# A change to a kernel

A Trainium2 kernel in raw Bass. Each change is traced through the code before it is run; then its result is given, and at the end why.

## The inputs

The reference program's inputs, by name, type and shape:

~~~text
L0_attn_hidden_states: float32 [1, 2048, 128]
L0_attn_w_attn: float32 [128, 384]
L0_attn_b_attn: float32 [384]
L0_attn_w_proj: float32 [128, 128]
L0_attn_b_proj: float32 [128]
L0_ffn_w_gate: float32 [352, 128]
L0_ffn_w_up: float32 [352, 128]
L0_ffn_w_down: float32 [128, 352]
~~~

## The kernel

This version passes the check below. Parts that the changes do not touch are left out, as marked.

~~~python
from contextlib import ExitStack
import concourse.bass as bass
from concourse import mybir
F32 = mybir.dt.float32
BF16 = mybir.dt.bfloat16
I32 = mybir.dt.int32
ALU = mybir.AluOpType
ACT = mybir.ActivationFunctionType
AX_X = mybir.AxisListType.X
P = 128
S, D = 2048, 128
NT = S // P
NH = 16
HD = D // NH
SCALE = float(HD) ** -0.5
GQ = 512
NG = S // GQ
# ... lines 18 to 30 stand in the diff
FFN_BANK = 3
WORK = 3
WORK_BANK = 4
OUT_BANK = 7
# ... lines 35 to 51 stand in the diff
POOL_NS, POOL_START = 1.95, 330
SILU_VEC, SILU_POOL = 3900, 3300
SLACK = 4000
def plan():
# ... lines 56 to 58 left out
    for u, (g, hq) in enumerate(units):
        for a in range(TPG):
            for j in range(4):
                for c in range(g, NG):
                    work = TPG - a if c == g else TPG
# ... lines 64 to 68 left out
    order, pair_vec = [], []
# ... lines 70 to 81 left out
        for (x0, y0), (x1, y1) in zip(corners, corners[1:]):
# ... lines 83 to 85 left out
    def some_maxes(goal):
        nonlocal i, ahead, vec_time, rows_at
        while i < len(maxes) and (ahead < goal or maxes[i][1] == 0):
            item, work = maxes[i]
            i += 1
            if item[0] == "parts":
                stages[0:0] = [("parts", item[1], k) for k in range(PARTS_STAGES)]
                continue
            if rows_at is not None and i >= rows_at[0]:
                order.append(rows_at[1])
                rows_at = None
            order.append(item)
            ahead += work
            vec_time += VEC_START + VEC_NS * P * work
            flush(False)
# ... lines 101 to 138 left out
    for n, w in enumerate(head_work):
        while len(at) < NT and passed >= FFN_AT + FFN_GAP * len(at):
            at.append(n)
# ... lines 142 to 158 stand in the diff
            done += head_work[n]
            order.append(("st", n))
# ... lines 161 to 193 left out
def build(nc, x, w_attn, b_attn, w_proj, b_proj, w_gate, w_up, w_down, out):
    units, steps, order, pair_vec = plan()
    max_items = [o for o in order if o[0] == "max"]
    max_no = {o: n for n, o in enumerate(max_items)}
# ... lines 198 to 210 left out
    def parts_of(u):
        g, hq = units[u]
        return g, hq, len(range(g, NG))
    with ExitStack() as ctx:
        def sb(name, shape, dt):
            return ctx.enter_context(nc.sbuf_tensor(name, shape, dt))
        def sem(name):
            return ctx.enter_context(nc.semaphore(name))
        psum = ctx.enter_context(nc.psum_tensor("psum", [P, 8, 512], F32))
        xin = sb("xin", [P, NT, D], F32)
# ... lines 221 to 228 stand in the diff
        dist = sb("dist", [P, S], F32)
        invd = sb("invd", [P, S // P + 1], F32)
        vaug = sb("vaug", [P, NT, VC * NH + 32 - VC], F32)
        xnT = sb("xnT", [P, S], F32)
# ... lines 233 to 238 left out
        wa = sb("wa", [P, 3 * D], F32)
# ... lines 240 to 242 left out
        wdT = sb("wdT", [P, 3, D], F32)
        bqk = sb("bqk", [P, 2], F32)
        brow = sb("brow", [1, 2 * D], F32)
# ... lines 246 to 251 stand in the diff
        amax = sb("amax", [P, NB], F32)
# ... lines 253 to 278 stand in the diff
        xn_ready = sem("xn_ready")
        xnT_psum = sem("xnT_psum")
        xnT_ready = sem("xnT_ready")
        qkv_psum = sem("qkv_psum")
        qk_f32 = sem("qk_f32")
        part1_ready = sem("part1_ready")
        rest1_ready = sem("rest1_ready")
# ... lines 286 to 301 stand in the diff
        wT_ready = sem("wT_ready")
        gu_psum = sem("gu_psum")
# ... lines 304 to 320 left out
        mT_ready = sem("mT_ready")
        mrow_loaded = [sem(f"mrow_loaded{i}") for i in range(2)]
# ... lines 323 to 336 left out
        def work_bank(n):
            return WORK_BANK + n % WORK
        def qkv_bank(ci):
            return 4 if ci == 0 else 0
        def score_bank(e):
            return e % SB
# ... lines 343 to 346 left out
        gate_psum = psum[:, FFN_BANK, 0:F]
        famax = psum[:, FFN_BANK, F:F + F // BLK]
# ... lines 349 to 380 stand in the diff
                sp.dma_start(xw[:, o:o + 2 * P].rearrange("p (t k) -> p t k", t=2),
                             w[0:2 * P, :].rearrange("(t p) k -> p t k", p=P)).then_inc(w_loaded, 16)
# ... lines 383 to 431 stand in the diff
                    sp.wait_ge(down_used, TPG * (o[1] + 1))
                    sp.dma_start(out_t[:, TPG * g:TPG * (g + 1), :],
                                 xin[:, TPG * g:TPG * (g + 1), :]).then_inc(stored, 16)
            sp.wait_ge(stored, 16 * NG)
# ... lines 436 to 493 stand in the diff
                if o[0] == "minor":
                    u = o[1]
# ... lines 496 to 503 left out
                if o[0] == "quant":
# ... lines 505 to 511 left out
                    g_.tensor_tensor(v.rearrange("p (a b) -> p a b", b=BLK), v.rearrange("p (a b) -> p a b", b=BLK),
                                     fsc[:].rearrange("p (a o) -> p a o", o=1).to_broadcast([P, F // BLK, BLK]),
                                     ALU.mult).then_inc(hq_ready, 1)
# ... lines 515 to 542 stand in the diff
                        ins = a_.activation(
                            vaug[:, TPG * c + a, 0:VC * NH].rearrange("p (h e) -> p h e", e=VC)[:, :, 0:HD],
# ... lines 545 to 550 stand in the diff
                    bank = work_bank(work_no[o])
                    if m < 2:
                        a_.activation((wgT, wuT)[m][:], psum[:, bank, 0:F], ACT.Identity).then_inc(wT_ready, 1)
# ... lines 554 to 557 left out
                if o[0] == "xqT":
                    c = o[1]
                    act.wait_ge(xqT_psum, c + 1)
                    a_.activation(xqT[:, GQ * c:GQ * (c + 1)], psum[:, work_bank(work_no[o]), :],
                                  ACT.Identity).then_inc(xqT_ready, 1)
# ... lines 563 to 569 stand in the diff
                    a_.activation(fbuf[:, 1], psum[:, work_bank(work_no[o]), 0:F], ACT.Identity).then_inc(up_copied, 1)
                if o[0] == "curve":
# ... lines 572 to 588 left out
                if o[0] == "st":
                    e = o[1]
                    p = e // 2
                    _, _, _, n = head(e)
# ... lines 593 to 598 stand in the diff
                    a_.activation(bank if pair_vec[p] else slot(p)[:, e % 2, 0:n], bank,
                                  ACT.Exp, scale=SCALE).then_inc(exp_done, 1)
                if o[0] == "rows":
                    u = o[1]
                    act.wait_ge(mT_psum, u + 1)
                    if u >= 2:
                        act.wait_ge(mrow_loaded[u % 2], 16 * PARTS * (u // 2))
# ... lines 606 to 611 stand in the diff
                    if g >= 1:
                        act.wait_ge(proj_psum, g)
                    a_.activation(attT, psum[:, work_bank(work_no[o]), :], ACT.Identity).then_inc(attT_ready, 1)
# ... lines 615 to 621 left out
        def _(vec):
            v_ = nc.vector
            count = [0]
            def seq(ins):
                count[0] += 1
                ins.then_inc(vec_seq, 1)
                vec.wait_ge(vec_seq, count[0])
# ... lines 629 to 682 stand in the diff
                    up, v, h = (fbuf[:, m] for m in range(1, 4))
                    c = up
                    fb = F // BLK
                    hb = h.rearrange("p (a b) -> p a b", b=BLK)
                    if k == 0:
                        vec.wait_ge(curve_ready, 2 * i + 2)
                        vec.wait_ge(up_copied, i + 1)
                        ins = v_.scalar_tensor_tensor(out=gate_psum, in0=v, scalar=1.0, in1=gate_psum,
# ... lines 691 to 693 left out
                    if k == 1:
                        ins = v_.scalar_tensor_tensor(out=gate_psum, in0=gate_psum, scalar=0.5, in1=h,
                                                      op0=ALU.mult, op1=ALU.mult)
                    if k == 2:
                        ins = v_.tensor_tensor(h, gate_psum, up, ALU.mult)
# ... lines 699 to 704 left out
                    if k == 6:
                        ins = v_.scalar_tensor_tensor(out=v.rearrange("p (a b) -> p a b", b=BLK), in0=hb,
# ... lines 707 to 721 left out
                if o[0] == "max":
                    _, u, a, j, c = o
# ... lines 724 to 729 left out
                if o[0] == "parts":
                    _, u, k = o
# ... lines 732 to 739 left out
                    else:
                        if u >= 2:
                            vec.wait_ge(mT_psum, u - 1)
                        v_.tensor_reduce(mpart[:, s, :, 0], mxp[:, s, :, 0:nc_].rearrange("p (a j) c -> p a j c", j=4),
                                         AX_X, ALU.max, negate=True).then_inc(mneg_ready, 1)
                if o[0] == "weigh" and pair_vec[o[1] // 2]:
                    e = o[1]
# ... lines 747 to 753 stand in the diff
                    v_.tensor_tensor(slot(p)[:, e % 2, 0:n], psum[:, score_bank(e), 0:n], weights(d, n),
                                     ALU.mult).then_inc(weighed_vec, 1)
                if o[0] == "norm":
                    u = o[1]
                    g, hq, _ = parts_of(u)
# ... lines 759 to 769 left out
                if o[0] == "add":
# ... lines 771 to 775 left out
                    projected = psum[:, work_bank(work_no[("project", o[1])]), :].rearrange("p (t d) -> p t d", d=D)
                    v_.tensor_tensor(res, projected, res,
                                     ALU.add).then_inc(fin_ready, 1)
# ... lines 779 to 792 stand in the diff
                kind, which = work_items[n - WORK][0:2]
                if kind == "max":
# ... lines 795 to 807 left out
                else:
                    pe.wait_ge(fin_ready, which + 1)
# ... lines 810 to 819 stand in the diff
                        mm(psum[:, bank + t, :], wa[:, D * t:D * (t + 1)], xnT[:, GQ * c:GQ * (c + 1)],
                           start=True, stop=True).then_inc(qkv_psum, 1)
# ... lines 822 to 829 left out
                if o[0] in ("wT", "xqT"):
                    i = o[1]
# ... lines 832 to 851 stand in the diff
                    t = TILES[i]
                    if i == 0:
# ... lines 854 to 868 left out
                if o[0] == "down":
# ... lines 870 to 873 left out
                    mm(down_out, ones[:], brow[:, D:2 * D], start=False, stop=True).then_inc(down_psum, 1)
                if o[0] == "max":
# ... lines 876 to 887 stand in the diff
                        pe.wait_ge(qk_f32, 2)
# ... lines 889 to 896 stand in the diff
                if o[0] == "rows":
# ... lines 898 to 901 left out
                    rows = psum[0:4 * PARTS, work_bank(w), 0:GQ // 2].bitcast(BF16)
# ... lines 903 to 906 left out
                if o[0] == "st":
                    e = o[1]
                    u, b, d, n = head(e)
                    g, hq, _ = parts_of(u)
# ... lines 911 to 915 left out
                    if b == NT - 1 and e % 4 == 0:
                        pe.wait_ge(mrow_loaded[u % 2], 16 * PARTS * (u // 2 + 1))
                    if e >= SB and pair_vec[(e - SB) // 2]:
# ... lines 919 to 926 stand in the diff
                    ins.then_inc(st_psum, 1)
                if o[0] == "pv":
                    _, u, b = o
                    g, hq, _ = parts_of(u)
# ... lines 931 to 941 left out
                if o[0] == "close":
                    u = o[1]
                    bank = work_bank(work_no[o])
# ... lines 945 to 950 left out
                if o[0] == "turn":
                    g = o[1]
                    bank = work_bank(work_no[o])
# ... lines 954 to 958 left out
                if o[0] == "project":
                    g = o[1]
                    bank = work_bank(work_no[o])
# ... lines 962 to 970 left out
def kernel(**inputs):
# ... lines 972 to 977 left out
    for name in _INS:
        a = _np.ascontiguousarray(inputs[name])
        arrays[f"in_{name}_dram"] = a
        args.append(nc.dram_tensor(f"in_{name}_dram", a.shape, _mybir.dt.from_np(a.dtype), kind="ExternalInput").ap())
# ... lines 982 to 988 left out
~~~

## The check

Each version is built for the chip and then run in the instruction-level simulator with its race detector on. The run must end, and the outputs must be finite and agree with the reference within bounds. A version can fail by a data race, a semaphore race, a deadlock, NaN or inf, wrong values, a read of memory that it has not written, or a refusal by the build. The simulator fills memory that was never written with NaN and refuses most reads of bytes that still belong to an earlier tile. The race detector takes semaphore waits and drains, with what follows from them, as order. Queue order serves between TensorE's matmuls and transposes, except in the row-tile case below; on another engine it does not order a compute instruction's write after an earlier compute instruction's read, whatever the distance. It also counts as data races, when nothing orders them, two engines on one PSUM bank and 32-partition quadrant, reads included; two matmuls from different row tiles of one tiling mode into one bank and quadrant; and two Pool instructions in which different Q7 cores both read or both write the same 16 partitions, the cores being counted from each operand's start partition. A wait on an engine's compute instruction covers its earlier compute instructions. Most reads of SBUF or PSUM bytes last written under another tensor's name are refused, padding included.

## Change 1, to the kernel above

~~~diff
--- before.py
+++ after.py
@@ -18,13 +18,14 @@
 TPG = GQ // P
 NQ = NH // 4
 PARTS = 3
-ROWS_PAD = 96
-MROW = ROWS_PAD
+MROW = PARTS * PARTS * HD
 F = 352
 BLK = 16
 FCH = [(0, 128), (128, 128), (256, 96)]
 XW = S + 6 * P + F
 NB = XW // BLK
+WHALF = (XW - S) // 2
+PIECES = [(S, WHALF), (S + WHALF, WHALF)] + [(S - GQ * (k + 1), GQ) for k in range(NG)]
 VC = HD + 1
 SLOTS = 8
 SB = 3
@@ -35,17 +36,16 @@
 LAG = 12
 NEG = -1e30
 EPS = 1e-5
-LIST = P * (S // P + 1)
 BELOW_TIE = 1.0 - 3 * 2.0 ** -23
 EXPONENT = 0x7F800000
 ROUND = 1.5 * 2.0 ** 22
 CHUNKS = [3, 2, 1, 0]
 GROUPS = [3, 1, 0, 2]
 TILES = [TPG * g + a for g in GROUPS for a in range(TPG)]
-FIRST_LEAD = 40 + 3 * 16
+UNIT0 = 40
+FIRST_LEAD = UNIT0 + 3 * 16
 SOON, SOON_MORE = 32, 24
 ROWS_LATER = 8
-BEFORE_TURNS = 18
 FFN_AT, FFN_GAP = 30, 125
 PARTS_STAGES, SILU_STAGES = 2, 9
 VEC_NS, VEC_START = 1.05, 70
@@ -142,17 +142,33 @@
         passed += w
     for tile, n in enumerate(at):
         late += [(n, ("gu", tile)), (n, ("curve", tile)), (n + 2, ("silu", tile))]
-    for ci in range(NG):
-        order.append(("qkv", ci))
-        for k in range(4):
-            if ci >= 2:
-                some_maxes(ahead + 1)
-            order.append(("split", 2 * ci + k // 2, k % 2))
-        if ci < 2:
-            order += [("fp4", k) for k in ((0, 1, 2), (3, 4))[ci]]
-    some_maxes(BEFORE_TURNS * TPG)
+    def project_chunk(ci):
+        order.extend([("xnT", ci), ("qkv", ci)])
+    def split_chunk(ci):
+        order.extend(("split", 2 * ci + t, k) for k in range(2) for t in range(2))
+    def take_maxes(work):
+        some_maxes(ahead + work)
+    order += [("ln", 0), ("inv",)]
+    project_chunk(0)
+    order.append(("ln", 1))
+    split_chunk(0)
+    project_chunk(1)
+    order.append(("ln", 2))
+    order.append(("dist",))
+    split_chunk(1)
+    project_chunk(2)
+    order.append(("ln", 3))
+    project_chunk(3)
+    take_maxes(UNIT0 / 2)
+    split_chunk(2)
+    take_maxes(UNIT0 / 2)
+    order.extend([("fp4", 0), ("fp4", 1)])
+    split_chunk(3)
+    take_maxes(UNIT0 / 2)
+    order.extend([("fp4", 2), ("fp4", 3)])
+    some_maxes(FIRST_LEAD)
+    order.extend([("fp4", 4), ("fp4", 5)])
     order += [("wT", m) for m in range(3)] + [("xqT", c) for c in range(NG)]
-    some_maxes(FIRST_LEAD)
     for n in range(len(head_work) + LAG + 28):
         now = n
         if n < len(head_work):
@@ -221,8 +237,6 @@
         xw = sb("xw", [P, XW], F32)
         ring = sb("ring", [P, SLOTS, 2, GQ], F32)
         ring_flat = ring[:].rearrange("p a b c -> p (a b c)")
-        qv = ring_flat[:, 0:XW]
-        qc = ring_flat[:, XW:2 * XW]
         kop = sb("kop", [P, NH, S], BF16)
         qop = sb("qop", [P, 2, NH, GQ], BF16)
         fbuf = xw[:, 0:4 * F].rearrange("p (k f) -> p k f", k=4)
@@ -246,6 +260,7 @@
         ones = sb("ones", [1, P], F32)
         identf = sb("identf", [P, P], F32)
         identb = sb("identb", [P, P], BF16)
+        flip = sb("flip", [P, P], F32)
         tri_q = sb("tri_q", [P, P], BF16)
         tri_k = sb("tri_k", [P, P], BF16)
         st1 = sb("st1", [P, 6, NT], F32)
@@ -253,26 +268,33 @@
         sc = sb("sc", [P, NB], F32)
         fsc = sb("fsc", [P, F // BLK], F32)
         qf = osb
-        ones3 = ring_flat[0:PARTS, 2 * SLOTS * GQ - GQ:2 * SLOTS * GQ]
-        qr = ring_flat[:, 2 * XW:2 * XW + 2 * GQ].rearrange("p (t n) -> p t n", t=2)
-        qpart = sb("qpart", [P, 2, PARTS, GQ], BF16)
+        qc = [sb(f"qc{i}", [P, WHALF], F32) for i in range(2)]
+        ones3 = qc[1][0:PARTS, 0:GQ]
+        sq = ring_flat[:, 0:GQ].rearrange("p (t d) -> p t d", d=D)
+        hankel = ring_flat[:, GQ:GQ + S]
+        qr = ring_flat[:, GQ + S:3 * GQ + S].rearrange("p (t n) -> p t n", t=2)
+        qpart = [sb("qpart", [P, 2, PARTS, GQ], BF16)[:],
+                 ring_flat[:, 2 * SLOTS * GQ - PARTS * GQ:2 * SLOTS * GQ].bitcast(BF16).rearrange(
+                     "p (t i n) -> p t i n", t=2, i=PARTS)]
         mxp = sb("mxp", [P, 2, TPG * 4, NG], F32)
         mneg = sb("mneg", [P, 2, TPG, 4], F32)
         mres = sb("mres", [P, 2, TPG, 4], F32)
         mpart = sb("mpart", [P, 2, TPG, PARTS, 4], BF16)
         mrow = sb("mrow", [4 * PARTS, 2, GQ], BF16)
         inv_dram = nc.dram_tensor("inv_dram", [P * (S // P + 1)], F32, kind="Internal").ap()
-        rows_dram = nc.dram_tensor("rows_dram", [P * LIST], F32, kind="Internal").ap()
-        parts_dram = nc.dram_tensor("parts_dram", [2, PARTS, P, S], BF16, kind="Internal").ap()
-        x_loaded = sem("x_loaded")
+        parts_dram = nc.dram_tensor("parts_dram", [2, NG, PARTS, HD, NH, GQ], BF16, kind="Internal").ap()
+        x_loaded = [sem(f"x_loaded{c}") for c in range(NG)]
+        wa_loaded = sem("wa_loaded")
         w_loaded = sem("w_loaded")
         zeroed = sem("zeroed")
+        hankel_loaded = sem("hankel_loaded")
+        dist_psum = sem("dist_psum")
+        dist_ready = sem("dist_ready")
         pool_seq = sem("pool_seq")
         consts_ready = sem("consts_ready")
         iota_ready = sem("iota_ready")
         inv_ready = sem("inv_ready")
         inv_stored = sem("inv_stored")
-        dist_loaded = sem("dist_loaded")
         vec_seq = sem("vec_seq")
         var_ready = sem("var_ready")
         std_ready = sem("std_ready")
@@ -286,16 +308,16 @@
         part2_ready = sem("part2_ready")
         part3_ready = sem("part3_ready")
         v_ready = sem("v_ready")
-        parts_stored = [sem(f"parts_stored{i}") for i in range(2)]
+        parts_stored = [sem(f"parts_stored{n}") for n in range(2 * NG)]
         ones_source = sem("ones_source")
-        k_zeroed = sem("k_zeroed")
-        q_zeroed = sem("q_zeroed")
         vones_ready = sem("vones_ready")
         kop_loaded = [sem(f"kop_loaded{c}") for c in range(NG)]
         qop_loaded = [sem(f"qop_loaded{c}") for c in range(NG)]
+        quad_loaded = sem("quad_loaded")
         ones_rows = sem("ones_rows")
         round_ready = sem("round_ready")
         xwq_ready = sem("xwq_ready")
+        fp4_seq = sem("fp4_seq")
         xqT_psum = sem("xqT_psum")
         xqT_ready = sem("xqT_ready")
         wT_psum = sem("wT_psum")
@@ -349,32 +371,29 @@
         down_out = psum[:, FFN_BANK, 0:D]
         x_t = x[0].rearrange("(t p) d -> p t d", p=P)
         out_t = out[0].rearrange("(t p) d -> p t d", p=P)
-        N_W = 10
-        def load_qop(sp, gi):
-            g = GROUPS[gi]
-            cols = slice(GQ * g, GQ * (g + 1))
-            if gi < 2:
-                sp.wait_ge(q_zeroed, gi + 1)
-            sp.wait_ge(parts_stored[0], 16 * (CHUNKS.index(g) + 1))
+        N_W = 6
+        def part(n, i):
+            return qpart[n // 2 % 2][:, n % 2, i]
+        def load_k(sp, c, h0, h1, signal):
             for i in range(PARTS):
-                for j in range(PARTS):
-                    r = HD * (PARTS * i + j)
-                    sp.dma_start(qop[r:r + HD, gi % 2, :, :],
-                                 parts_dram[0, i, :, cols].rearrange("(h d) n -> d h n", d=HD)
-                                 ).then_inc(qop_loaded[g], 16)
+                r = PARTS * HD * i
+                sp.dma_start(kop[r:r + PARTS * HD, h0:h1, GQ * c:GQ * (c + 1)],
+                             parts_dram[1, c, :, :, h0:h1].rearrange("j d h n -> (j d) h n")).then_inc(signal, 16)
+        def load_q(sp, gi, h0, h1, signal):
+            for i in range(PARTS):
+                r = PARTS * HD * i
+                part_i = parts_dram[0, GROUPS[gi], i:i + 1, :, h0:h1].rearrange("i d h n -> i d (h n)")
+                sp.dma_start(qop[r:r + PARTS * HD, gi % 2, h0:h1, :].rearrange("p h n -> p (h n)"),
+                             part_i.to_broadcast([PARTS, HD, (h1 - h0) * GQ])).then_inc(signal, 16)
         def slot(p):
             return ring[:, p % SLOTS]
         def weights(d, n):
             return dist[:, S - P - P * d:S - P - P * d + n]
         @block.sync
         def _(sp):
-            for c in range(NG):
-                sp.dma_start(xin[:, TPG * c:TPG * (c + 1), :], x_t[:, TPG * c:TPG * (c + 1), :]).then_inc(x_loaded, 16)
-            sp.dma_start(wa[:], w_attn).then_inc(w_loaded, 16)
-            sp.dma_start(bqk[:], b_attn[0:2 * D].rearrange("(t p) -> p t", p=P),
-                         allow_slow_non_contiguous=True).then_inc(w_loaded, 16)
-            sp.dma_start(brow[:, 0:D], b_attn[2 * D:3 * D].rearrange("(a n) -> a n", a=1)).then_inc(w_loaded, 16)
-            sp.dma_start(brow[:, D:2 * D], b_proj.rearrange("(a n) -> a n", a=1)).then_inc(w_loaded, 16)
+            for c in CHUNKS:
+                sp.dma_start(xin[:, TPG * c:TPG * (c + 1), :], x_t[:, TPG * c:TPG * (c + 1), :]
+                             ).then_inc(x_loaded[c], 16)
             sp.wait_ge(zeroed, 1)
             for m, w in enumerate((w_gate, w_up)):
                 o = S + 3 * P * m
@@ -383,49 +402,42 @@
                 sp.dma_start(xw[0:F - 2 * P, o + 2 * P:o + 3 * P], w[2 * P:F, :]).then_inc(w_loaded, 16)
             sp.dma_start(xw[:, S + 6 * P:XW], w_down).then_inc(w_loaded, 16)
             sp.dma_start(wp[:], w_proj).then_inc(w_loaded, 16)
-            sp.wait_ge(inv_ready, 1)
-            sp.dma_start(inv_dram.rearrange("(p n) -> p n", p=P), invd[:]).then_inc(inv_stored, 16)
-            sp.wait_ge(inv_stored, 16)
-            sp.dma_start(rows_dram.rearrange("(c y) -> c y", c=P),
-                         bass.AP(inv_dram.tensor, 0, [[0, P], [1, LIST]])).then_inc(inv_stored, 16)
-            sp.wait_ge(inv_stored, 32)
-            sp.dma_start(dist[:], bass.AP(rows_dram.tensor, P - 1, [[LIST - 1, P], [1, S]])).then_inc(dist_loaded, 16)
-            for ci, c in enumerate(CHUNKS):
-                cols = slice(GQ * c, GQ * (c + 1))
-                for t in range(2):
-                    n = 2 * ci + t
-                    sp.wait_ge(part3_ready, n + 1)
-                    sp.dma_start(parts_dram[t, :, :, cols].rearrange("i p n -> p i n"),
-                                 qpart[:, t]).then_inc(parts_stored[t], 16)
-                sp.wait_ge(parts_stored[1], 16 * (ci + 1))
-                sp.wait_ge(k_zeroed, ci + 1)
-                for i in range(PARTS):
-                    for j in range(PARTS):
-                        r = HD * (PARTS * i + j)
-                        sp.dma_start(kop[r:r + HD, :, cols],
-                                     parts_dram[1, j, :, cols].rearrange("(h d) n -> d h n", d=HD)
-                                     ).then_inc(kop_loaded[c], 16)
-                if c in GROUPS[:2]:
-                    load_qop(sp, GROUPS.index(c))
             sp.wait_ge(ones_source, 1)
-            sp.wait_ge(k_zeroed, NG)
             sp.dma_start(kop[MROW:MROW + PARTS].rearrange("p h (s n) -> p (h s) n", n=2 * GQ),
                          ones3.bitcast(BF16).rearrange("p (o n) -> p o n", o=1).to_broadcast(
                              [PARTS, NH * S // (2 * GQ), 2 * GQ])).then_inc(ones_rows, 16)
+            sp.wait_ge(inv_ready, 1)
+            sp.dma_start(inv_dram.rearrange("(p n) -> p n", p=P), invd[:]).then_inc(inv_stored, 16)
+            for ci, c in enumerate(CHUNKS):
+                for i, ready in enumerate((part1_ready, part2_ready, part3_ready)):
+                    for t in range(2):
+                        n = 2 * ci + t
+                        sp.wait_ge(ready, n + 1)
+                        sp.dma_start(parts_dram[t, c, i].rearrange("d h n -> h d n"), part(n, i)).then_inc(parts_stored[n], 16)
+                if ci == 0:
+                    sp.wait_ge(parts_stored[0], 16 * PARTS)
+                    load_q(sp, 0, 0, 4, quad_loaded)
+                    sp.wait_ge(parts_stored[1], 16 * PARTS)
+                    load_k(sp, c, 0, 4, quad_loaded)
+                    sp.wait_ge(inv_stored, 16)
+                    sp.dma_start(hankel, bass.AP(inv_dram.tensor, 0, [[1, P], [1, S]])).then_inc(hankel_loaded, 16)
+                    load_q(sp, 0, 4, NH, qop_loaded[c])
+                    load_k(sp, c, 4, NH, kop_loaded[c])
+                    continue
+                sp.wait_ge(parts_stored[2 * ci + 1], 16 * PARTS)
+                load_k(sp, c, 0, NH, kop_loaded[c])
+                if c == GROUPS[1]:
+                    sp.wait_ge(parts_stored[2 * ci], 16 * PARTS)
+                    load_q(sp, 1, 0, NH, qop_loaded[c])
             for o in order:
-                if o[0] == "rows":
-                    u = o[1]
-                    g, hq, _ = parts_of(u)
-                    sp.wait_ge(mT_ready, u + 1)
-                    for i in range(PARTS):
-                        sp.dma_start(qop[MROW + i:MROW + i + 1, u // NQ % 2, 4 * hq:4 * hq + 4, :],
-                                     mrow[4 * i:4 * i + 4, u % 2, :]).then_inc(mrow_loaded[u % 2], 16)
                 if o[0] == "st":
                     u, _, d, _ = head(o[1])
                     gi = u // NQ
                     if o[1] % 4 == 3 and d == 0 and units[u][1] == NQ - 1 and gi + 2 < NG:
                         sp.wait_ge(st_psum, o[1] + 1)
-                        load_qop(sp, gi + 2)
+                        g = GROUPS[gi + 2]
+                        sp.wait_ge(parts_stored[2 * CHUNKS.index(g)], 16 * PARTS)
+                        load_q(sp, gi + 2, 0, NH, qop_loaded[g])
                 if o[0] == "store":
                     g = GROUPS[o[1]]
                     sp.wait_ge(fin_ready, o[1] + 1)
@@ -436,58 +448,49 @@
         @block.gpsimd
         def _(pool):
             g_ = nc.gpsimd
-            g_.memset(xw[:, S:S + 6 * P], 0.0).then_inc(zeroed, 1)
-            g_.memset(ones[:], 1.0).then_inc(pool_seq, 1)
+            g_.iota(invd[:].bitcast(I32), pattern=[[-1, S // P + 1]], base=S,
+                    channel_multiplier=-(S // P + 1)).then_inc(iota_ready, 1)
             g_.memset(identf[:], 0.0).then_inc(pool_seq, 1)
             g_.memset(identb[:], 0.0).then_inc(pool_seq, 1)
-            g_.memset(tri_q[:], 0.0).then_inc(pool_seq, 1)
-            g_.memset(tri_k[:], 0.0).then_inc(pool_seq, 1)
-            g_.memset(mxp[:].rearrange("p a b c -> p (a b c)"), NEG).then_inc(pool_seq, 1)
-            pool.wait_ge(pool_seq, 6)
+            pool.wait_ge(pool_seq, 2)
             for m in (identf, identb):
                 g_.affine_select(out=m[:], in_=m[:], compare_op=ALU.not_equal, fill=1.0, base=0,
                                  pattern=[[-1, P]], channel_multiplier=1).then_inc(consts_ready, 1)
+            g_.memset(ones[:], 1.0).then_inc(consts_ready, 1)
+            g_.memset(xw[:, S:S + 6 * P], 0.0).then_inc(zeroed, 1)
+            g_.memset(ones3, 1.0019378662109375).then_inc(ones_source, 1)
+            g_.memset(tri_q[:], 0.0).then_inc(pool_seq, 1)
+            g_.memset(tri_k[:], 0.0).then_inc(pool_seq, 1)
+            g_.memset(flip[:], 0.0).then_inc(pool_seq, 1)
+            g_.memset(mxp[:].rearrange("p a b c -> p (a b c)"), NEG).then_inc(pool_seq, 1)
+            pool.wait_ge(pool_seq, 6)
+            g_.affine_select(out=flip[:], in_=flip[:], compare_op=ALU.not_equal, fill=1.0, base=1 - P,
+                             pattern=[[1, P]], channel_multiplier=1).then_inc(consts_ready, 1)
             g_.affine_select(out=tri_q[:], in_=tri_q[:], compare_op=ALU.is_ge, fill=NEG, base=0,
                              pattern=[[1, P]], channel_multiplier=-1).then_inc(consts_ready, 1)
             g_.affine_select(out=tri_k[:], in_=tri_k[:], compare_op=ALU.is_ge, fill=NEG, base=0,
                              pattern=[[-1, P]], channel_multiplier=1).then_inc(consts_ready, 1)
-            g_.iota(invd[:].bitcast(I32), pattern=[[-1, S // P + 1]], base=S,
-                    channel_multiplier=-(S // P + 1)).then_inc(iota_ready, 1)
-            pool.wait_ge(iota_ready, 1)
-            pool.wait_ge(consts_ready, 4)
-            def zero_k(ci):
-                c = CHUNKS[ci]
-                g_.memset(kop[64:P, :, GQ * c:GQ * (c + 1)].bitcast(F32), 0.0).then_inc(k_zeroed, 1)
-                pool.wait_ge(k_zeroed, ci + 1)
-            def zero_q(slot_):
-                g_.memset(qop[64:P, slot_].rearrange("p a b -> p (a b)").bitcast(F32), 0.0).then_inc(q_zeroed, 1)
-                pool.wait_ge(q_zeroed, slot_ + 1)
-            zero_k(0)
-            zero_q(0)
             heads = vaug[:, :, 0:VC * NH].rearrange("p t (h e) -> p t h e", e=VC)
             g_.memset(heads[:, :, :, HD:VC], 1.0).then_inc(vones_ready, 1)
             g_.memset(vaug[:, :, VC * NH:], 1.0).then_inc(vones_ready, 1)
-            g_.memset(ones3, 1.0019378662109375).then_inc(ones_source, 1)
-            pool.wait_ge(vones_ready, 2)
-            pool.wait_ge(ones_source, 1)
-            zero_k(1)
-            zero_q(1)
-            zero_k(2)
-            zero_k(3)
-            pool.wait_ge(round_ready, 1)
-            g_.tensor_tensor(qv, qv, qc, ALU.add).then_inc(pool_seq, 1)
-            pool.wait_ge(pool_seq, 7)
-            g_.tensor_tensor(qv, qv, qc, ALU.subtract).then_inc(pool_seq, 1)
-            pool.wait_ge(pool_seq, 8)
-            g_.tensor_tensor(qv.rearrange("p (a b) -> p a b", b=BLK), qv.rearrange("p (a b) -> p a b", b=BLK),
-                             sc[:].rearrange("p (a o) -> p a o", o=1).to_broadcast([P, NB, BLK]),
-                             ALU.mult).then_inc(xwq_ready, 1)
             for o in order:
+                if o[0] == "fp4":
+                    n = o[1]
+                    x0, w = PIECES[n]
+                    v, c = xw[:, x0:x0 + w], qc[n % 2][:, 0:w]
+                    pool.wait_ge(round_ready, n + 1)
+                    g_.tensor_tensor(v, v, c, ALU.add).then_inc(fp4_seq, 1)
+                    pool.wait_ge(fp4_seq, 2 * n + 1)
+                    g_.tensor_tensor(v, v, c, ALU.subtract).then_inc(fp4_seq, 1)
+                    pool.wait_ge(fp4_seq, 2 * n + 2)
+                    blocks = v.rearrange("p (a b) -> p a b", b=BLK)
+                    g_.tensor_tensor(blocks, blocks, sc[:, x0 // BLK:(x0 + w) // BLK].rearrange(
+                        "p (a o) -> p a o", o=1).to_broadcast([P, w // BLK, BLK]), ALU.mult).then_inc(xwq_ready, 1)
                 if o[0] == "weigh" and o[1] % 2 == 1 and not pair_vec[o[1] // 2]:
                     p = o[1] // 2
                     _, _, d, n = head(o[1])
                     if weighed(p, False) == 0:
-                        pool.wait_ge(dist_loaded, 16)
+                        pool.wait_ge(dist_ready, NG)
                     pool.wait_ge(exp_done, 2 * p + 2)
                     both = weights(d, n).rearrange("p (o n) -> p o n", o=1).to_broadcast([P, 2, n])
                     g_.tensor_tensor(slot(p)[:, :, 0:n], slot(p)[:, :, 0:n], both, ALU.mult).then_inc(weighed_pool, 1)
@@ -515,28 +518,41 @@
         @block.scalar
         def _(act):
             a_ = nc.scalar
-            act.wait_ge(var_ready, 1)
-            a_.activation(st1[:, 3], st1[:, 2], ACT.Sqrt).then_inc(std_ready, 1)
-            for ci, c in enumerate(CHUNKS):
-                act.wait_ge(xnT_psum, ci + 1)
-                a_.activation(xnT[:, GQ * c:GQ * (c + 1)], psum[:, c, :], ACT.Identity).then_inc(xnT_ready, 1)
-            act.wait_ge(w_loaded, 16 * N_W)
+            act.dma_start(wa[:], w_attn).then_inc(wa_loaded, 16)
+            act.dma_start(bqk[:], b_attn[0:2 * D].rearrange("(t p) -> p t", p=P),
+                          allow_slow_non_contiguous=True).then_inc(wa_loaded, 16)
+            act.dma_start(brow[:, 0:D], b_attn[2 * D:3 * D].rearrange("(a n) -> a n", a=1)).then_inc(wa_loaded, 16)
+            act.dma_start(brow[:, D:2 * D], b_proj.rearrange("(a n) -> a n", a=1)).then_inc(wa_loaded, 16)
+            def deviation(ci):
+                act.wait_ge(var_ready, ci + 1)
+                tiles = slice(TPG * CHUNKS[ci], TPG * CHUNKS[ci] + TPG)
+                a_.activation(st1[:, 3, tiles], st1[:, 2, tiles], ACT.Sqrt).then_inc(std_ready, 1)
+            deviation(0)
+            act.wait_ge(wa_loaded, 16 * 4)
             for o in order:
+                if o[0] == "xnT":
+                    ci, c = o[1], CHUNKS[o[1]]
+                    act.wait_ge(xnT_psum, ci + 1)
+                    a_.activation(xnT[:, GQ * c:GQ * (c + 1)], psum[:, FFN_BANK, :], ACT.Identity).then_inc(xnT_ready, 1)
                 if o[0] == "qkv":
                     ci, c = o[1], CHUNKS[o[1]]
                     for t in range(2):
                         n = 2 * ci + t
                         act.wait_ge(qkv_psum, 3 * ci + t + 1)
+                        if ci >= 2:
+                            act.wait_ge(parts_stored[n - 4], 16 * PARTS)
+                        a_.activation(part(n, 0), psum[:, qkv_bank(ci) + t, :], ACT.Identity,
+                                      bias=bqk[:, t:t + 1]).then_inc(part1_ready, 1)
                         if ci >= 1:
-                            act.wait_ge(part3_ready, n - 1)
+                            act.wait_ge(rest1_ready, n - 1)
                         a_.activation(qf[:, t], psum[:, qkv_bank(ci) + t, :], ACT.Identity,
                                       bias=bqk[:, t:t + 1]).then_inc(qk_f32, 1)
-                        act.wait_ge(qk_f32, n + 1)
-                        if ci >= 1:
-                            act.wait_ge(parts_stored[t], 16 * ci)
-                        a_.activation(qpart[:, t, 0], qf[:, t], ACT.Identity).then_inc(part1_ready, 1)
+                        if t == 0 and ci + 1 < NG:
+                            deviation(ci + 1)
+                    for t in range(2):
+                        n = 2 * ci + t
                         act.wait_ge(rest1_ready, n + 1)
-                        a_.activation(qpart[:, t, 1], qr[:, t], ACT.Identity).then_inc(part2_ready, 1)
+                        a_.activation(part(n, 1), qr[:, t], ACT.Identity).then_inc(part2_ready, 1)
                     act.wait_ge(qkv_psum, 3 * ci + 3)
                     act.wait_ge(vones_ready, 2)
                     for a in range(TPG):
@@ -545,6 +561,11 @@
                             psum[:, qkv_bank(ci) + 2, P * a:P * (a + 1)].rearrange("p (h d) -> p h d", d=HD),
                             ACT.Identity)
                     ins.then_inc(v_ready, 1)
+                if o[0] == "dist":
+                    for k in range(NG):
+                        act.wait_ge(dist_psum, k + 1)
+                        a_.activation(dist[:, GQ * k:GQ * (k + 1)], psum[:, OUT_BANK, :], ACT.Identity
+                                      ).then_inc(dist_ready, 1)
                 if o[0] == "wT":
                     m = o[1]
                     act.wait_ge(wT_psum, m + 1)
@@ -563,7 +584,7 @@
                 if o[0] == "gu":
                     i = o[1]
                     if i == 0:
-                        act.wait_ge(xwq_ready, 1)
+                        act.wait_ge(xwq_ready, len(PIECES))
                     else:
                         act.wait_ge(hT_psum, i)
                     act.wait_ge(gu_psum, i + 1)
@@ -593,6 +614,9 @@
                     bank = psum[:, score_bank(e), 0:n]
                     if e == 0:
                         act.wait_ge(part3_ready, 2 * NG)
+                    if e == 12:
+                        for store in parts_stored:
+                            act.wait_ge(store, 16 * PARTS)
                     act.wait_ge(st_psum, e + 1)
                     if not pair_vec[p] and p >= SLOTS:
                         act.wait_ge(pv_done, (p - SLOTS) // 2 + 1)
@@ -606,6 +630,11 @@
                     w = work_no[o]
                     a_.activation(mrow[:, u % 2, :], psum[0:4 * PARTS, work_bank(w), 0:GQ // 2].bitcast(BF16),
                                   ACT.Identity).then_inc(mT_ready, 1)
+                    hq = parts_of(u)[1]
+                    act.wait_ge(mT_ready, u + 1)
+                    for i in range(PARTS):
+                        act.dma_start(qop[MROW + i:MROW + i + 1, u // NQ % 2, 4 * hq:4 * hq + 4, :],
+                                      mrow[4 * i:4 * i + 4, u % 2, :]).then_inc(mrow_loaded[u % 2], 16)
                 if o[0] == "turn":
                     g = o[1]
                     act.wait_ge(attT_psum, g + 1)
@@ -629,54 +658,67 @@
             def spread(ap, n, k):
                 return ap.rearrange("p (a o) -> p a o", o=1).to_broadcast([P, n, k])
             xn = xw[:, 0:S].rearrange("p (t d) -> p t d", d=D)
-            sq = ring_flat[:, S:2 * S].rearrange("p (t d) -> p t d", d=D)
-            vec.wait_ge(x_loaded, 16 * NG)
-            seq(v_.tensor_reduce(st1[:, 0], xin[:], AX_X, ALU.add))
-            seq(v_.tensor_scalar(st1[:, 1], st1[:, 0], 1.0 / D, None, ALU.mult))
-            seq(v_.tensor_tensor(xn, xin[:], spread(st1[:, 1], NT, D), ALU.subtract))
-            seq(v_.tensor_tensor(sq, xn, xn, ALU.mult))
-            seq(v_.tensor_reduce(st1[:, 0], sq, AX_X, ALU.add))
-            v_.tensor_scalar(st1[:, 2], st1[:, 0], 1.0 / D, EPS, ALU.mult, ALU.add).then_inc(var_ready, 1)
-            vec.wait_ge(std_ready, 1)
-            seq(v_.reciprocal(st1[:, 4], st1[:, 3]))
-            seq(v_.tensor_tensor(st1[:, 4], st1[:, 4], st1[:, 2], ALU.mult))
-            seq(v_.tensor_tensor(st1[:, 5], st1[:, 4], st1[:, 3], ALU.add))
-            seq(v_.tensor_scalar(st1[:, 4], st1[:, 5], 0.5, None, ALU.mult))
-            seq(v_.reciprocal(st1[:, 5], st1[:, 4]))
-            v_.tensor_tensor(xn, xn, spread(st1[:, 5], NT, D), ALU.mult).then_inc(xn_ready, 1)
-            vec.wait_ge(iota_ready, 1)
-            seq(v_.tensor_copy(invd[:], invd[:].bitcast(I32)))
-            seq(v_.tensor_scalar(invd[:], invd[:], 1.0, None, ALU.max))
-            v_.reciprocal(invd[:], invd[:]).then_inc(inv_ready, 1)
-            def fp4_stage(n):
+            def layernorm(ci):
+                t0 = TPG * CHUNKS[ci]
+                tiles = slice(t0, t0 + TPG)
+                x_c, xn_c, sq_c = xin[:, tiles], xn[:, tiles], sq
+                vec.wait_ge(x_loaded[CHUNKS[ci]], 16)
+                seq(v_.tensor_reduce(st1[:, 0, tiles], x_c, AX_X, ALU.add))
+                seq(v_.tensor_scalar(st1[:, 1, tiles], st1[:, 0, tiles], 1.0 / D, None, ALU.mult))
+                seq(v_.tensor_tensor(xn_c, x_c, spread(st1[:, 1, tiles], TPG, D), ALU.subtract))
+                seq(v_.tensor_tensor(sq_c, xn_c, xn_c, ALU.mult))
+                seq(v_.tensor_reduce(st1[:, 0, tiles], sq_c, AX_X, ALU.add))
+                v_.tensor_scalar(st1[:, 2, tiles], st1[:, 0, tiles], 1.0 / D, EPS, ALU.mult,
+                                 ALU.add).then_inc(var_ready, 1)
+                vec.wait_ge(std_ready, ci + 1)
+                seq(v_.reciprocal(st1[:, 4, tiles], st1[:, 3, tiles]))
+                seq(v_.tensor_tensor(st1[:, 4, tiles], st1[:, 4, tiles], st1[:, 2, tiles], ALU.mult))
+                seq(v_.tensor_tensor(st1[:, 5, tiles], st1[:, 4, tiles], st1[:, 3, tiles], ALU.add))
+                seq(v_.tensor_scalar(st1[:, 4, tiles], st1[:, 5, tiles], 0.5, None, ALU.mult))
+                seq(v_.reciprocal(st1[:, 5, tiles], st1[:, 4, tiles]))
+                v_.tensor_tensor(xn_c, xn_c, spread(st1[:, 5, tiles], TPG, D), ALU.mult).then_inc(xn_ready, 1)
+            def inverse_list():
+                vec.wait_ge(iota_ready, 1)
+                seq(v_.tensor_copy(invd[:], invd[:].bitcast(I32)))
+                seq(v_.tensor_scalar(invd[:], invd[:], 1.0, None, ALU.max))
+                v_.reciprocal(invd[:], invd[:]).then_inc(inv_ready, 1)
+            def fp4_scale(n):
+                x0, w = PIECES[n]
+                v, c, of = xw[:, x0:x0 + w], qc[n % 2][:, 0:w], slice(x0 // BLK, (x0 + w) // BLK)
+                blocks = v.rearrange("p (a b) -> p a b", b=BLK)
                 if n == 0:
                     vec.wait_ge(w_loaded, 16 * N_W)
-                    vec.wait_ge(xn_ready, 1)
-                    seq(v_.tensor_reduce(amax[:], blocks, AX_X, ALU.max, apply_absolute_value=True))
-                    seq(v_.tensor_scalar(sc[:], amax[:], 1.0 / 6.0, 1e-12, ALU.mult, ALU.max))
                 if n == 1:
-                    seq(v_.reciprocal(amax[:], sc[:]))
-                if n == 2:
-                    seq(v_.scalar_tensor_tensor(out=qv.rearrange("p (a b) -> p a b", b=BLK), in0=blocks,
-                                                scalar=BELOW_TIE, in1=spread(amax[:], NB, BLK),
-                                                op0=ALU.mult, op1=ALU.mult))
-                if n == 3:
-                    seq(v_.tensor_scalar(qc.bitcast(I32), qv.bitcast(I32), EXPONENT, None, ALU.bitwise_and))
-                if n == 4:
-                    v_.tensor_scalar(qc, qc, 1.0, ROUND, ALU.max, ALU.mult).then_inc(round_ready, 1)
-            blocks = xw[:].rearrange("p (a b) -> p a b", b=BLK)
+                    vec.wait_ge(ones_rows, 16)
+                if n >= 2:
+                    vec.wait_ge(fp4_seq, 2 * n - 2)
+                    vec.wait_ge(xnT_psum, n - 1)
+                seq(v_.tensor_reduce(amax[:, of], blocks, AX_X, ALU.max, apply_absolute_value=True))
+                seq(v_.tensor_scalar(sc[:, of], amax[:, of], 1.0 / 6.0, 1e-12, ALU.mult, ALU.max))
+                seq(v_.reciprocal(amax[:, of], sc[:, of]))
+                seq(v_.scalar_tensor_tensor(out=blocks, in0=blocks, scalar=BELOW_TIE,
+                                            in1=spread(amax[:, of], w // BLK, BLK), op0=ALU.mult, op1=ALU.mult))
+                seq(v_.tensor_scalar(c.bitcast(I32), v.bitcast(I32), EXPONENT, None, ALU.bitwise_and))
+                v_.tensor_scalar(c, c, 1.0, ROUND, ALU.max, ALU.mult).then_inc(round_ready, 1)
             for o in order:
+                if o[0] == "ln":
+                    layernorm(o[1])
+                if o[0] == "inv":
+                    inverse_list()
                 if o[0] == "fp4":
-                    fp4_stage(o[1])
+                    fp4_scale(o[1])
                 if o[0] == "split":
                     _, n, k = o
                     t = n % 2
                     if k == 0:
                         vec.wait_ge(part1_ready, n + 1)
-                        v_.tensor_tensor(qr[:, t], qf[:, t], qpart[:, t, 0], ALU.subtract).then_inc(rest1_ready, 1)
+                        vec.wait_ge(qk_f32, n + 1)
+                        if n >= 2:
+                            vec.wait_ge(part3_ready, n - 1)
+                        v_.tensor_tensor(qr[:, t], qf[:, t], part(n, 0), ALU.subtract).then_inc(rest1_ready, 1)
                     else:
                         vec.wait_ge(part2_ready, n + 1)
-                        v_.tensor_tensor(qpart[:, t, 2], qr[:, t], qpart[:, t, 1],
+                        v_.tensor_tensor(part(n, 2), qr[:, t], part(n, 1),
                                          ALU.subtract).then_inc(part3_ready, 1)
                 if o[0] == "silu":
                     _, i, k = o
@@ -747,7 +789,7 @@
                     p = e // 2
                     _, _, d, n = head(e)
                     if weighed(p, True) == 0 and e % 2 == 0:
-                        vec.wait_ge(dist_loaded, 16)
+                        vec.wait_ge(dist_ready, NG)
                     vec.wait_ge(exp_done, e + 1)
                     if p >= SLOTS:
                         vec.wait_ge(pv_done, (p - SLOTS) // 2 + 1)
@@ -779,14 +821,7 @@
         @block.tensor
         def _(pe):
             mm = nc.tensor.matmul
-            pe.wait_ge(consts_ready, 4)
-            pe.wait_ge(xn_ready, 1)
-            for c in CHUNKS:
-                for t in range(TPG * c, TPG * (c + 1)):
-                    ins = nc.tensor.transpose(psum[:, c, P * (t % TPG):P * (t % TPG + 1)],
-                                              xw[:, P * t:P * (t + 1)], identf[:])
-                ins.then_inc(xnT_psum, 1)
-            pe.wait_ge(w_loaded, 16 * N_W)
+            pe.wait_ge(consts_ready, 3)
             def work_free(n):
                 if n < WORK:
                     return
@@ -810,10 +845,29 @@
             seen_k = [False] * NG
             seen_q = [False] * NG
             for o in order:
+                if o[0] == "xnT":
+                    ci, c = o[1], CHUNKS[o[1]]
+                    pe.wait_ge(xn_ready, ci + 1)
+                    if ci >= 1:
+                        pe.wait_ge(xnT_ready, ci)
+                    for t in range(TPG * c, TPG * (c + 1)):
+                        ins = nc.tensor.transpose(psum[:, FFN_BANK, P * (t % TPG):P * (t % TPG + 1)],
+                                                  xw[:, P * t:P * (t + 1)], identf[:])
+                    ins.then_inc(xnT_psum, 1)
+                if o[0] == "dist":
+                    pe.wait_ge(hankel_loaded, 16)
+                    pe.wait_ge(consts_ready, 6)
+                    for k in range(NG):
+                        if k >= 1:
+                            pe.wait_ge(dist_ready, k)
+                        mm(psum[:, OUT_BANK, :], flip[:], hankel[:, GQ * k:GQ * (k + 1)],
+                           start=True, stop=True).then_inc(dist_psum, 1)
                 if o[0] == "qkv":
                     ci, c = o[1], CHUNKS[o[1]]
                     bank = qkv_bank(ci)
-                    pe.wait_ge(xnT_ready, ci + 1 if ci == 0 else NG)
+                    if ci == 0:
+                        pe.wait_ge(wa_loaded, 16 * 4)
+                    pe.wait_ge(xnT_ready, ci + 1)
                     for t in range(2):
                         if ci >= 2:
                             pe.wait_ge(qk_f32, 2 * (ci - 1) + t + 1)
@@ -832,20 +886,20 @@
                     bank = work_bank(work_no[o])
                     work_free(work_no[o])
                 if o[0] == "wT":
-                    pe.wait_ge(xwq_ready, 1)
+                    pe.wait_ge(xwq_ready, len(PIECES))
                     for m, (f0, k) in enumerate(FCH):
                         if i < 2:
                             c0 = S + 3 * P * i + P * m
-                            ins = nc.tensor.transpose(psum[:, bank, f0:f0 + k], qv[0:k, c0:c0 + P], identf[0:k, 0:k])
+                            ins = nc.tensor.transpose(psum[:, bank, f0:f0 + k], xw[0:k, c0:c0 + P], identf[0:k, 0:k])
                         else:
                             c0 = S + 6 * P + f0
-                            ins = nc.tensor.transpose(psum[0:k, bank, P * m:P * (m + 1)], qv[:, c0:c0 + k], identf[:])
+                            ins = nc.tensor.transpose(psum[0:k, bank, P * m:P * (m + 1)], xw[:, c0:c0 + k], identf[:])
                     ins.then_inc(wT_psum, 1)
                 if o[0] == "xqT":
-                    pe.wait_ge(xwq_ready, 1)
+                    pe.wait_ge(xwq_ready, len(PIECES))
                     for t in range(TPG * i, TPG * (i + 1)):
                         ins = nc.tensor.transpose(psum[:, bank, P * (t % TPG):P * (t % TPG + 1)],
-                                                  qv[:, P * t:P * (t + 1)], identf[:])
+                                                  xw[:, P * t:P * (t + 1)], identf[:])
                     ins.then_inc(xqT_psum, 1)
                 if o[0] == "gu":
                     i = o[1]
@@ -876,12 +930,16 @@
                     _, u, a, j, c = o
                     g, hq, _ = parts_of(u)
                     h = 4 * hq + j
-                    if not seen_q[g]:
+                    m = max_no[o]
+                    if m == 0:
+                        pe.wait_ge(quad_loaded, 16 * 6)
+                        pe.wait_ge(consts_ready, 6)
+                    if u >= 1 and not seen_q[g]:
                         seen_q[g] = True
-                        pe.wait_ge(qop_loaded[g], 16 * 9)
-                    if not seen_k[c]:
+                        pe.wait_ge(qop_loaded[g], 16 * 3)
+                    if u >= 1 and not seen_k[c]:
                         seen_k[c] = True
-                        pe.wait_ge(kop_loaded[c], 16 * 9)
+                        pe.wait_ge(kop_loaded[c], 16 * 3)
                     w = work_no[o]
                     work_free(w)
                     if w == 0:
@@ -889,8 +947,8 @@
                         pe.wait_ge(v_ready, 1)
                     k0 = P * (TPG * g + a) if c == g else GQ * c
                     n = GQ * (c + 1) - k0
-                    ins = mm(psum[:, work_bank(w), 0:n], qop[0:ROWS_PAD, u // NQ % 2, h, P * a:P * (a + 1)],
-                             kop[0:ROWS_PAD, h, k0:k0 + n], start=True, stop=(c != g))
+                    ins = mm(psum[:, work_bank(w), 0:n], qop[0:MROW, u // NQ % 2, h, P * a:P * (a + 1)],
+                             kop[0:MROW, h, k0:k0 + n], start=True, stop=(c != g))
                     if c == g:
                         ins = mm(psum[:, work_bank(w), 0:P], identb[:], tri_q[:], start=False, stop=True)
                     ins.then_inc(scores_psum, 1)
@@ -919,8 +977,8 @@
                         pe.wait_ge(weighed_vec, heads_weighed(e - SB + 1))
                     elif e >= SB:
                         pe.wait_ge(exp_done, e - SB + 1)
-                    ins = mm(psum[:, score_bank(e), 0:n], kop[:, h, P * b:P * (b + 1)],
-                             qop[:, u // NQ % 2, h, 0:n], start=True, stop=(d >= TPG))
+                    ins = mm(psum[:, score_bank(e), 0:n], kop[0:MROW + PARTS, h, P * b:P * (b + 1)],
+                             qop[0:MROW + PARTS, u // NQ % 2, h, 0:n], start=True, stop=(d >= TPG))
                     if d < TPG:
                         ins = mm(psum[:, score_bank(e), P * d:P * (d + 1)], identb[:], tri_k[:],
                                  start=False, stop=True)
~~~

### Trace

**1. Hunks in order.**
- Constants: `MROW` goes from 96 to 72. `WHALF`=(3168-2048)/2=560. `PIECES` has 6 entries.
- `plan`: new items "ln", "inv", "xnT" and "dist". `split_chunk`, `take_maxes` and six "fp4" items; maxes now start after `project_chunk(3)`.
- Buffers: `qv` goes; `flip`, `qc[0..1]`, `hankel`, `sq`, `qr` and a second `qpart` in the ring are set.
- Semaphores: `x_loaded` and `parts_stored` become lists; `wa_loaded`, `hankel_loaded`, `dist_psum`, `dist_ready`, `quad_loaded`, `fp4_seq` are new; `k_zeroed`, `q_zeroed`, `dist_loaded` go.
- SP: `N_W`=6, `load_k`/`load_q`, hankel load.
- Pool: constants reordered, per-piece fp4.
- ACT: weight loads, `deviation`, "xnT" through bank 3, "dist" through bank 7, `mrow` DMAs.
- Vector: layernorm per chunk, `fp4_scale`, splits.
- PE: "xnT" and "dist" items, max over 72 rows, st over 75.

**2. DMA counts.** `w_loaded`: two per gate and up, plus `w_down` and `w_proj`, is 6, equal to `N_W`. `wa_loaded`: 4. `quad_loaded`: 3 q + 3 k = 96. `parts_stored[n]`: three parts, 48. `qop_loaded` and `kop_loaded`: 48 each. All agree with their waits.

**3. Row layout.** q rows 24i+8j+d hold q part i, broadcast over j. k rows hold part j through "(j d) h n". That equals the old HD*(3i+j). St reads rows 0:75, where 72:75 come from `ones3` and `mrow`. No pad row is read any more.

**4. Hankel.** `hankel[p,s]`=inv[p+s], last index 127+2047=2174, below 2176. `flip` is 1 where p+i=127, so dist[i,s]=inv[127-i+s]. The old AP gave offset 127-p+s: the same values.

**5. Ring aliases.** Is a slot written while old data is in use? `sq` is 0:512, `hankel` 512:2560, `qr` 2560:3584, `qpart[1]` 6656:8192. Slot 6 begins at 6144 and is first used at e=12, where ACT waits for all `parts_stored`. For slots 0 to 3, `act.wait_ge(part3_ready, 2 * NG)` covers Vector, and ACT's own `dist_psum` waits cover the PE reads of `hankel`. Closed.

**6. fp4 in place.** Piece 2 is xn columns 1536:2048 (chunk 3). `vec.wait_ge(xnT_psum, n - 1)` at n=2 asks for 1, so chunk 3 has been transposed. `qc[0]` is reused after `fp4_seq` 2, past both Pool reads of it. `ones3` in `qc[1]` is protected by `ones_rows` at n=1. Holds. Whether the unseen quant lines count `pool_seq` cannot be told.

**7. Order of the prologue.** By the new `plan` lines: ln0, inv, xnT0, qkv0, ln1, split0, xnT1, qkv1, ln2, dist, split1, xnT2, qkv2, ln3, xnT3, qkv3, maxes to +20, split2, maxes, fp4 0 and 1, split3.

**8. First trip, ci=0.** ACT in qkv0 writes part(0,0) and qf, runs `deviation(1)` (waits `var_ready` 2, from ln1, ahead of split0 on Vector), then t=1, then `act.wait_ge(rest1_ready, 1)`. Vector has finished ln1 and does split(0,0). It progresses. SP stores the parts, loads the first quad and hankel.

**9. Middle trip, ci=1.** `deviation(2)` needs ln2, which is before split1 on Vector. `rest1_ready` 3 and 4 come from split1. Vector skips "dist". PE's dist needs `hankel_loaded`, which SP issues after chunk 0's stores and `inv_stored`. ACT reaches "dist" after qkv1, whose waits are met by split1. It also progresses.

**10. Trip ci=2: can ACT leave qkv2?** ACT first gets `qkv_psum` and `parts_stored[0]`, both available. `deviation(3)` waits `var_ready` 4, from ln3, which Vector reaches after split1: met. The second loop of the same item then has `act.wait_ge(rest1_ready, n + 1)` with n=4, so 5. Splits 0 and 1 gave `rest1_ready`=4. The fifth increment is ("split", 4, 0), in `split_chunk(2)`.

**11. What stands before split2 on Vector?** `take_maxes(UNIT0 / 2)` calls `some_maxes(ahead + 20)`. Its loop appends while `ahead < goal`. Unit 0 (group 3) has works 4,4,4,4,3,3, giving 22, so about six maxes come first. Each reduces scores that PE must have put into a work bank; the Vector lines of "max" are not printed, but no value exists before PE's matmul.

**12. What stands before the first max on PE?** xnT3 and qkv3. In qkv3, ci=3: `pe.wait_ge(xnT_ready, ci + 1)` asks for 4. `xnT_ready` is incremented only by ACT's "xnT" item, once per chunk. ACT has given 3. The fourth belongs to ("xnT", 3), which follows ("qkv", 2) in ACT's program.

**13. Closing the chain.** ACT in qkv2 waits for Vector's split(4,0). Vector waits for PE's first max. PE waits in qkv3 for ACT's xnT3, behind qkv2. Could ACT copy xnT3 earlier? Its only "xnT" branch is in this loop, and its wait for `rest1_ready` blocks the queue. Could PE run the max first? The semaphore wait sits in its program ahead of it. The former plan put maxes between qkv2 and split(4,0), before qkv3, with `xnT` copied in the preamble, so no such cycle existed. Lines 161 to 193 are unseen, but nothing printed reorders these items, and all engines walk the same `order`.

**14. Remaining places.** Bank 3 is reused by xnT after `xnT_ready` ci; bank 7 by dist after `dist_ready` k. Both are separate from qkv banks 4–6 and 0–2. `mrow` DMAs on ACT follow `mT_ready` u+1; for u two groups on, `mT_psum` follows PE's `qop_loaded`, which follows SP's `st_psum` wait. The SBUF growth is 4480 for `qc` plus 512 for `flip`; the total cannot be formed because declarations are left out. The `load_q` destination [24, X] against source [3, 8, X] has equal element counts, as the existing `mrow` DMA also relies on unequal ranks.

**15. Weighing.** No race or layout fault was found before the third chunk. The three-engine cycle ACT → Vector → PE → ACT rests on queue order and exact counts (5 against 4, 4 against 3), independent of timing, and is met before any output. The forecast is a deadlock; the residual doubt is the unseen tail of `plan` and the SBUF total.

Verdict before the run: it deadlocks (chance of passing: 5 in 100).

### Result

The version deadlocked.

~~~text
DeadlockException: Deadlock detected!
simulate(): machine quiescent with 25 timeline(s) still parked — deadlock:
  core 0 I-116: parked on SemWait { wait: SyncWait { sync_type: semaphore, id: 125, ant_name: Some("part2_ready"), wait_mode: sem_ge_imm, wait_value: Some(5), wait_reg: None }, receive_overhead_ns: 0 }
  core 0 I-202: parked on SemWait { wait: SyncWait { sync_type: semaphore, id: 148, ant_name: Some("round_ready"), wait_mode: sem_ge_imm, wait_value: Some(1), wait_reg: None }, receive_overhead_ns: 35 }
  core 0 I-3204: parked on SemWait { wait: SyncWait { sync_type: semaphore, id: 169, ant_name: Some("scores_psum"), wait_mode: sem_ge_imm, wait_value: Some(1), wait_reg: None }, receive_overhead_ns: 7 }
[cut]
~~~

## Trying a fix

Step 13's cycle is confirmed. Vector is parked on `scores_psum` 1, the first max; SP's `part2_ready` 5 needs ACT past `rest1_ready` 5 in qkv2; Pool's `round_ready` 1 is downstream. ACT's and PE's lines are cut. Projecting chunk 3 after `split_chunk(2)` keeps the early maxes.

~~~diff
--- before.py
+++ after.py
@@ -159,7 +159,7 @@
     project_chunk(2)
     order.append(("ln", 3))
-    project_chunk(3)
     take_maxes(UNIT0 / 2)
     split_chunk(2)
+    project_chunk(3)
     take_maxes(UNIT0 / 2)
     order.extend([("fp4", 0), ("fp4", 1)])
~~~

PE reaches the first maxes after qkv2, needing only chunk 3's quad data. Vector then runs split2, ACT leaves qkv2 and supplies `xnT_ready` 4 for qkv3. Before split3 only about 17 maxes are taken, so a "rows" item, which would need ACT while it waits in qkv3, likely comes later. Remaining risks are the unseen `flush` and `work_free` lines, the `pool_seq` count in quant, the SBUF total, and faults that the early deadlock hid. Chance of passing: 82 in 100.

The patched version passed the check.

The pass confirms that moving `project_chunk(3)` behind `split_chunk(2)` cures the cycle without an added wait; the patched version was not run on a chip. It gives up projecting chunk 3 ahead of the first maxes. Moving `split_chunk(2)` ahead of `project_chunk(3)` is another place. The forecast's "needing only chunk 3's quad data" is false: `pe.wait_ge(consts_ready, 6)` and `pe.wait_ge(v_ready, 1)` stand there too. The place of "rows" was guessed from left-out lines.

## Why change 1 failed

The deciding rule, from the code, is that every engine walks the one `order` and meets its waits in program order. Before the change, `xnT` was copied in ACT's preamble and the maxes ahead of the third chunk's splits came before ("qkv", 3). The Trainium skill's page on debugging hangs lists unsatisfiable waits as a cause, so a chip would hang too (not run).

The trace in hindsight. The forecast was right. One remark in step 1 is false, without effect on the forecast: `parts_stored` does not become a list, since it already was one of two semaphores and now has `2 * NG`, which is 8. Steps 10 to 13 decided it, and step 13 also names rightly what protected the earlier kernel. The doubts in step 14 about the SBUF total and the unequal ranks in `load_q` are settled by the patched version's pass. Steps 6 and 13 left unseen lines open (the `pool_seq` counts and the tail of `plan`); the pass shows that neither fails the check.

To carry over. When one shared list drives several in-order engines and items are moved in it, follow the waits of every engine through the items that now stand between a producer and its consumer. An engine may pass a later chunk's item first, as long as what that item waits for does not depend, directly or through other engines, on something that the engine supplies only further on.
